# A change to a kernel

A Trainium2 kernel in raw Bass. Each change is traced through the code before it is run; then its result is given, and at the end why.

## The inputs

From the reference program:

~~~python
kernel_name = 'mk_gps_d1_gnn_r16_cf8a9a'
~~~

The reference program's inputs, by name, type and shape:

~~~text
x: float32 [6250, 256]
src: int32 [100000]
dst: int32 [100000]
L0_gnn_W1: float32 [256, 256]
L0_gnn_b1: float32 [256]
L0_gnn_W2: float32 [256, 256]
L0_gnn_b2: float32 [256]
L0_mix_Wq: float32 [256, 256]
L0_mix_Wkv: float32 [512, 256]
L0_mix_Wproj: float32 [256, 256]
L0_mix_bproj: float32 [256]
L0_ffn_Wr: float32 [256, 8]
L0_ffn_br: float32 [8]
L0_ffn_ln_g: float32 [8, 256]
L0_ffn_ln_b: float32 [8, 256]
L0_ffn_W1: float32 [8, 256, 1024]
L0_ffn_b1: float32 [8, 1024]
L0_ffn_W2: float32 [8, 1024, 256]
L0_ffn_b2: float32 [8, 256]
~~~

## The kernel

This version passes the check below. Parts that the changes do not touch are left out, as marked.

~~~python
import concourse.bass as bass
from concourse import mybir
from contextlib import ExitStack
F32 = mybir.dt.float32
F32R = mybir.dt.float32r
I32 = mybir.dt.int32
U16 = mybir.dt.uint16
BF16 = mybir.dt.bfloat16
ALU = mybir.AluOpType
ACT = mybir.ActivationFunctionType
AX = mybir.AxisListType
DVE_ENGINE, PE_ENGINE, SP_ENGINE = mybir.EngineType.DVE, mybir.EngineType.PE, mybir.EngineType.SP
P = 128
N, D, E = 6250, 256, 100000
NT = -(-N // P)
TAIL = N - (NT - 1) * P
ET = -(-E // P)
EPAD = ET * P - E
PAD_DST = 1 << 14
SPI = 17
STEPS = NT * SPI
# ... lines 22 to 25 left out
BLOCKS = NT + STEPS - (ET + NT - 1)
PAIRS = -(-NT // 2)
# ... lines 28 to 31 left out
TURN = 16
BEHIND, FREED_AT = 16, 8
assert ROWS > BEHIND and ROWS & (ROWS - 1) == 0 and PAD_DST + NT < 1 << 16 and BLOCKS * D < 1 << 16 and ET < 1 << 16
HEADS, HD = 8, 32
NX, HID = 8, 1024
KC = D // P
HC = HID // P
TS = 256
# ... lines 40 to 43 left out
assert N <= FAR
# ... lines 45 to 49 left out
O_G = O_B1 + HC
O_B = O_G + KC
O_B2 = O_B + KC
SP_P, SP_W = 125, 800
assert SP_P * SP_W == E
XCH = 7
XIN = NT // XCH
assert NT % XCH == 0
WEIGHTS_AT = 9
LN_EPS = 1e-5
# ... lines 60 to 65 stand in the diff
    sems = {}
    def sem(name):
        if name not in sems:
            sems[name] = nc.alloc_semaphore(name=name)
        return sems[name]
    def retire(*kept):
# ... lines 72 to 76 left out
    def dram(name, shape, dt):
        return nc.dram_tensor(name, shape, dt, kind="Internal").ap()
    def sb(ctx, name, shape, dt=F32):
        return ctx.enter_context(nc.sbuf_tensor(name, shape, dt))
    def banks(ctx, n):
        return [ctx.enter_context(nc.psum_tensor(f"{ctx_name[0]}_bank{i}", [P, 512], F32)) for i in range(n)]
    ctx_name = ["p"]
    tallies = {}
    def link(eng, s, ins):
        tallies[s] = tallies.get(s, 0) + 1
        ins.then_inc(sem(s), 1)
        eng.wait_ge(sem(s), tallies[s])
# ... lines 89 to 95 stand in the diff
    e_dst_rows = e_dst.rearrange("(t p) o -> t (p o)", p=P)
    e_src_rows = e_src.rearrange("(t p) o -> t (p o)", p=P)
    def by_turn(eng, body):
        body(0, 0, True)
        body(1, 1, True)
        with eng.Fori(1, NT // 2) as n:
            body(n * 2, 0, False)
            body(n * 2 + 1, 1, False)
        body(NT - 1, 0, False)
    with whole, nc.allow_non_contiguous_dma("a few columns of one word"):
        node = sb(whole, "node", [P, BLOCKS, D])
        ident = sb(whole, "ident", [P, P])
        ones = sb(whole, "ones", [P, P])
        dis = sb(whole, "dis", [P, BLOCKS])
        valid = sb(whole, "valid", [P, NT])
        w_qkv = sb(whole, "w_qkv", [P, KC, 3 * D])
        w_proj = sb(whole, "w_proj", [P, KC, D])
        w_g = [sb(whole, f"w_g{i}", [P, KC, D]) for i in range(2)]
        b_g = [sb(whole, f"b_g{i}", [P, D]) for i in range(2)]
# ... lines 115 to 121 left out
        acc_ctx = ExitStack()
        acc = sb(acc_ctx, "acc", [P, BLOCKS * D])
        accv = acc[:, :].rearrange("p (t d) -> p t d", d=D)
        xnv = acc[:, 0:NT * DX].rearrange("p (t d) -> p t d", d=DX)
        steps_ctx = ExitStack()
        iota_n = sb(steps_ctx, "iota_n", [P, P])
        dloc = sb(steps_ctx, "dloc", [P, SG * P])
        srcs = sb(steps_ctx, "srcs", [P, ET], I32)
        words = sb(steps_ctx, "words", [3, SG * P, 2], U16)
        ctx_q = sb(steps_ctx, "ctx_q", [P, KC, D])
# ... lines 132 to 137 stand in the diff
        assert GP * 4 >= ET + NT - 1
        pre_ctx = ExitStack()
        first = sb(pre_ctx, "first", [P, SG], I32)
        tile_no = sb(pre_ctx, "tile_no", [P, SG])
        s_no = sb(pre_ctx, "s_no", [P, SG])
        iota_s = sb(pre_ctx, "iota_s", [P, SG * P])
# ... lines 144 to 149 left out
        def first_of_tiles(eng, edges, name):
            mid = edges[P * P:P * P * (SG - 1)].rearrange("(g p w) -> p g w", p=P, w=P)
            end = (ET - 1) * P
            eng.dma_start(first[1:P, 0:1], edges[P:P * P].rearrange("(p w) -> p w", w=P)[:, 0:1]).then_inc(sem(name), 16)
            eng.dma_start(first[:, 1:SG - 1, None], mid[:, :, 0:1]).then_inc(sem(name), 16)
            eng.dma_start(first[0:ET - 1 - (SG - 1) * P, SG - 1:SG],
                          edges[(SG - 1) * P * P:end].rearrange("(p w) -> p w", w=P)[:, 0:1]).then_inc(sem(name), 16)
            eng.dma_start(first[ET - 1 - (SG - 1) * P:ET - (SG - 1) * P, SG - 1:SG],
# ... lines 158 to 162 left out
        with ExitStack() as ph:
# ... lines 164 to 180 left out
            with nc.Block() as block:
                @block.sync
                def _(sp):
                    sp.dma_start(d_pm[:, 0:SP_W], dst.rearrange("(p w) -> p w", w=SP_W)).then_inc(sem("dpm"), 16)
                    sp.wait_ge(sem("edge_mem"), 4)
                    with nc.allow_non_contiguous_dma("one word per row of edges"):
                        sp.dma_start(d_pm[0:SP_P - 1, SP_W:SP_W + 1],
                                     dst.rearrange("(p w) -> p w", w=SP_W)[1:SP_P, 0:1]).then_inc(sem("dpm_next"), 16)
                        first_of_tiles(sp, dst, "first")
                    sp.dma_start(e_dst[0:E, :].rearrange("(a b) o -> a (b o)", a=32),
                                 dst.rearrange("(a b) -> a b", a=32)).then_inc(sem("copy_d"), 16)
                    sp.dma_start(e_dst[E:ET * P, :].rearrange("n o -> o n"), padd[:, :]).then_inc(sem("copy_d"), 16)
                    sp.dma_start(e_src[0:E, :].rearrange("(a b) o -> a (b o)", a=32),
                                 src.rearrange("(a b) -> a b", a=32)).then_inc(sem("copy_s"), 16)
                    sp.dma_start(e_src[E:ET * P, :].rearrange("n o -> o n"), pads[:, :]).then_inc(sem("copy_s"), 16)
                @block.scalar
                def _(a):
                    a.wait_ge(sem("dpm"), 16)
                    load_x(a, 0)
                @block.gpsimd
                def _(pool):
                    pool.memset(ones[:, :], 1.0).then_inc(sem("consts"), 1)
                    pool.memset(ident[:, :], 0.0).then_inc(sem("consts"), 1)
                    pool.memset(onesr[:, :], 1.0).then_inc(sem("consts"), 1)
                    pool.memset(valid[:, :], 1.0).then_inc(sem("consts"), 1)
                    pool.memset(hmask[:, :, :], 1.0).then_inc(sem("consts"), 1)
# ... lines 207 to 217 left out
                    pool.affine_select(out=hmask[:, :, :], in_=hmask[:, :, :], compare_op=ALU.is_ge, fill=0.0, base=0,
                                       pattern=[[P, KC], [-HD, HEADS]], channel_multiplier=1).then_inc(sem("consts"), 1)
# ... lines 220 to 222 left out
                    pool.affine_select(out=hmask[:, :, :], in_=hmask[:, :, :], compare_op=ALU.is_gt, fill=0.0, base=HD,
                                       pattern=[[-P, KC], [HD, HEADS]], channel_multiplier=-1).then_inc(sem("consts"), 1)
                    pool.tensor_copy(ident_b[:, :], ident[:, :]).then_inc(sem("consts"), 1)
# ... lines 226 to 236 left out
                    with pool.If(unordered > 0):
# ... lines 238 to 241 left out
                        with pool.Fori(0, SP_W) as j:
                            pool.tensor_copy(b_i[:, 0:1], rank_i[:, bass.ds(j, 1)]).then_inc(sem("ord_col"), 1)
                            pool.tensor_copy(b_i[:, 1:2], d_pm[:, bass.ds(j, 1)]).then_inc(sem("ord_col"), 1)
                            pool.tensor_copy(b_i[:, 2:3], s_pm[:, bass.ds(j, 1)]).then_inc(sem("ord_col"), 1)
# ... lines 246 to 257 left out
                def _(v):
# ... lines 259 to 262 left out
                    v.memset(zero[:, :], 0.0).then_inc(sem("zeroed"), 1)
# ... lines 264 to 274 left out
                    with v.If(unordered > 0):
# ... lines 276 to 281 left out
                        with v.Fori(0, NT) as b:
# ... lines 283 to 285 left out
                            v.tensor_tensor_scan(scan[:, :], onesr[:, :], mask[:, :], 0.0, ALU.mult, ALU.add).then_inc(sem("ord2"), 1)
# ... lines 287 to 291 left out
                            v.scalar_tensor_tensor(scan[:, :], scan[:, :], shift[:, :], mask[:, :], ALU.add, ALU.mult).then_inc(sem("ord2"), 1)
# ... lines 293 to 299 left out
                def _(t):
                    t.wait_ge(sem("consts"), 15)
                    t.wait_ge(sem("viol"), 1)
                    t.matmul(ps[0][0:1, 0:1], viol[:, :], ones[0:SP_P, 0:1], start=True, stop=True).then_inc(sem("viol_sum"), 1)
                    t.wait_ge(sem("flag"), 1)
                    unordered = t.value_load(flag[0:1, 0:1], min_val=0, max_val=1)
                    with t.If(unordered > 0):
                        with t.Fori(0, NT) as b:
                            t.wait_ge(sem("ord_tot"), b + 1)
                            t.matmul(ps[0][0:SP_P, 0:1], tri[0:SP_P, 0:SP_P], viol[:, :], start=True, stop=True)
                            t.matmul(ps[1][0:SP_P, 0:1], ones[0:SP_P, 0:SP_P], viol[:, :], start=True, stop=True).then_inc(sem("ord_sum"), 1)
# ... lines 311 to 313 left out
        with ExitStack() as ph:
# ... lines 315 to 317 left out
            before = sb(ph, "before", [P, SG, SG * P], BF16)
# ... lines 319 to 350 left out
            def count_out(eng, c, lo, hi, op):
                eng.wait_ge(sem("counted"), c + 1)
                op(cnt_s[:, :, lo:hi], ps[:, lo * SCOL:hi * SCOL].rearrange("q (p c) -> q c p", c=SCOL)
                   ).then_inc(sem(f"cnt_{c}"), 1)
            with nc.Block() as block:
                @block.sync
                def _(sp):
# ... lines 358 to 361 left out
                    sp.dma_start(rows_i[0:ET - full, 1, SG - 1, :], e_src_rows[full:ET, :]).then_inc(sem("rows_s"), 16)
# ... lines 363 to 375 left out
                    sp.dma_start(w_proj[:, :, :], wproj.rearrange("(c p) n -> p c n", p=P)).then_inc(sem("weights"), 16)
                    for i, (w, b) in enumerate(((gw1, gb1), (gw2, gb2))):
                        sp.dma_start(w_g[i][:, :, :], w.rearrange("(c p) n -> p c n", p=P)).then_inc(sem("weights"), 16)
                        sp.dma_start(b_g[i][:, :], b[None, :].to_broadcast([P, D])).then_inc(sem("weights"), 16)
                    sp.dma_start(b_proj[:, :], bproj[None, :].to_broadcast([P, D])).then_inc(sem("weights"), 16)
                    with nc.allow_non_contiguous_dma("small"):
                        sp.dma_start(w_r[:, :, :], wr.rearrange("(c p) n -> p c n", p=P)).then_inc(sem("weights"), 16)
                        sp.dma_start(b_r[:, :], br[None, :].to_broadcast([P, NX])).then_inc(sem("weights"), 16)
                    sp.wait_ge(sem("words"), 16)
                    sp.wait_ge(sem("weights"), 9 * 16)
                    for c in range(XIN):
                        sp.wait_ge(sem("scaled_v"), (c + 1) * len(SCALE_V))
                        sp.wait_ge(sem("scaled_a"), (c + 1) * len(SCALE_A))
                        sp.dma_start(table[0][c * XCH * P:(c + 1) * XCH * P, :].rearrange("(t p) d -> p t d", p=P),
                                     accv[:, c * XCH:(c + 1) * XCH, :]).then_inc(sem("tab0"), 16)
                    sp.wait_ge(sem("tab0"), XIN * 16)
                @block.gpsimd
                def _(pool):
                    pool.wait_ge(sem("copy_d"), 32)
                    for g in range(SG):
                        pool.wait_ge(sem("t_i"), g + 1)
                        at = bass.IndirectOffsetOnAxis(ap=t_i[:, g:g + 1], axis=0)
                        pool.indirect_dma_start(rows_i[:, 0, g, :], None, e_dst_rows, at).then_inc(sem("rows_d"), 16)
                    pool.wait_ge(sem("counted"), 2)
                    pool.memset(acc[:, NT * D:BLOCKS * D], 0.0).then_inc(sem("acc_tail"), 1)
                @block.vector
                def _(v):
# ... lines 403 to 409 left out
                                        ALU.is_ge).then_inc(sem("before"), 1)
# ... lines 411 to 420 left out
                    for k in range(2):
                        v.tensor_scalar(word_i[:, 0, :, k], t_i[:, :], 1.0, None, ALU.add).then_inc(sem("word_i"), 1)
                        v.tensor_scalar(word_i[:, 1, :, k], b_s[:, :], float(D), None, ALU.mult).then_inc(sem("word_i"), 1)
# ... lines 424 to 429 left out
                    for c, n in enumerate(CNT_P):
                        v.wait_ge(sem("b_s2"), c + 1)
                        v.tensor_tensor(bind[0:n, c, :, :], iota_k[0:n, None, :].to_broadcast([n, 4, NT]),
                                        b_s2[0:n, c, :, None].to_broadcast([n, 4, NT]), ALU.is_equal).then_inc(sem("bind"), 1)
# ... lines 434 to 470 left out
                    v.scalar_tensor_tensor(gap[:, :], gap[:, :], float(D) / 4.0, gap[:, :], ALU.mult, ALU.mult).then_inc(sem("gap"), 1)
# ... lines 472 to 474 left out
                    v.tensor_scalar(rstd0[:, :], sq[:, :], 1.0 / D, LN_EPS, ALU.mult, ALU.add).then_inc(sem("var"), 1)
# ... lines 476 to 480 left out
                    v.scalar_tensor_tensor(nmr0[:, :], mean2[:, :], -0.5, rstd0[:, :], ALU.mult, ALU.mult).then_inc(sem("nmr"), 1)
# ... lines 482 to 485 left out
                    v.reciprocal(dis[:, 0:NT], deg[:, :]).then_inc(sem("dis"), 1)
                    v.wait_ge(sem("dis"), 1)
                    v.wait_ge(sem("nmr"), 1)
                    v.tensor_tensor(by_x[:, :], rstd0[:, :], dis[:, 0:NT], ALU.mult).then_inc(sem("by"), 1)
                    v.tensor_tensor(by_1[:, :], nmr0[:, :], dis[:, 0:NT], ALU.mult).then_inc(sem("by"), 1)
# ... lines 491 to 497 left out
                def _(t):
                    for s in range(SG):
                        t.wait_ge(sem("before"), s + 1)
# ... lines 501 to 549 left out
                def _(a):
                    load_x(a, 1)
                    for j, (lo, hi) in enumerate(ROW_COLS):
                        a.wait_ge(sem("z_i"), j + 1)
                        a.activation(dloc[:, lo:hi], ps_dst[:, lo:hi], ACT.Copy).then_inc(sem("dloc"), 1)
                    a.wait_ge(sem("hi_i"), 1)
                    a.activation(hi_b[:, :], hi_i[:, :], ACT.Copy).then_inc(sem("hi_b"), 1)
                    a.wait_ge(sem("rows_s"), 32)
                    n = ET % P
                    a.activation(rows_f[:, 0:SG - 1, :], rows_i[:, 1, 0:SG - 1, :], ACT.Copy).then_inc(sem("rows_f"), 1)
                    a.activation(rows_f[0:n, SG - 1, :], rows_i[0:n, 1, SG - 1, :], ACT.Copy).then_inc(sem("rows_f"), 1)
                    for j, (lo, hi) in enumerate(((0, 4 * P), (4 * P, ET))):
                        a.wait_ge(sem("rows_t"), j + 3)
                        a.activation(srcs[:, lo:hi], ps_src[:, lo:hi], ACT.Copy).then_inc(sem("srcs"), 1)
# ... lines 564 to 572 left out
                    a.activation(deg[:, :], ps_deg, ACT.Sqrt, bias=ones[:, 0:1]).then_inc(sem("std"), 1)
# ... lines 574 to 588 left out
        def steps_until_free(n):
            _, regs = nc.values_load_multi_w_load_instructions(
# ... lines 591 to 593 left out
        def tiles_here(sp, layer):
            until = []
            for n in range(ET):
                sp.wait_ge(sem(f"slot_{n % ROWS}"), (n // ROWS + 1 + layer * -(-(ET - n % ROWS) // ROWS)) * 16)
# ... lines 598 to 610 left out
        def blocks_of(s):
            _, regs = nc.values_load_multi_w_load_instructions(
                words[1:2, s:min(s + LOADED, STEPS), 0], engines=(DVE_ENGINE,), min_val=0, max_val=(BLOCKS - 1) * D,
                skip_runtime_bounds_check_because="a step's tile is one of the step's number or less, by less than the blocks")
            return list(regs)
        def tiles_of(s):
            _, regs = nc.values_load_multi_w_load_instructions(
                words[0:1, s:min(s + LOADED, STEPS), 0], engines=(PE_ENGINE,), min_val=1, max_val=ET,
                skip_runtime_bounds_check_because="a count of tiles, 1 to ET")
            return list(regs)
        def step_add(v, layer, s, block):
            if s > 0:
                v.wait_ge(sem(f"added{layer}"), s)
            to = acc[:, bass.ds(block, D)]
            v.tensor_tensor(to, to, step_bank(s), ALU.add).wait_op(sem(f"summed{layer}"), s + 1, "sem-ge"
                                                                   ).then_inc(sem(f"added{layer}"), 1)
        def step_sum(t, layer, s, here):
            slot = t.snap(here & (ROWS - 1))
            t.to_reg(slot)
            if s < PSB:
                t.wait_ge(sem(f"selected{layer}"), s // FOUR + 1)
            else:
# ... lines 633 to 639 stand in the diff
            for s in range(STEPS):
                if s % LOADED == 1 and s + LOADED - 1 < STEPS:
                    blocks.extend(blocks_of(s + LOADED - 1))
                if s % FOUR == 2 and s + AHEAD < STEPS:
                    four_selects(v, layer, s + AHEAD)
# ... lines 645 to 658 stand in the diff
            return dense(buf[:, bass.ds(t, 1), :])
        with ExitStack() as ph:
            ctx_name[0] = "l0"
            rows = sb(ph, "rows0", [P, ROWS, D])
            rows_flat = rows[:, :, :].rearrange("p r d -> p (r d)")
            sel = sb(ph, "sel0", [P, SELS, P])
            xc = sb(ph, "xc0", [P, D])
            xt = sb(ph, "xt0", [P, KC, P])
            eq = sb(ph, "eq", [P, 2 * D])
            qk = sb(ph, "qk", [P, D])
# ... lines 669 to 678 stand in the diff
                @block.scalar
                def _(a):
                    def one(i, is_first):
                        if not is_first:
                            a.wait_ge(sem("m_xt_ps"), i)
                        a.activation(xc[:, :], tile(node, i), ACT.Identity, scale=rstd0[:, bass.ds(i, 1)],
                                     bias=nmr0[:, bass.ds(i, 1)]).then_inc(sem("m_xc"), 1)
                        a.wait_ge(sem("m_xt_ps"), i + 1)
                        a.activation(xt[:, :, :].rearrange("p c n -> p (c n)"), ps_t[:, 0:KC * P], ACT.Copy
                                     ).then_inc(sem("m_xt"), 1)
                        a.wait_ge(sem("m_qkv"), i + 1)
                        if not is_first:
                            a.wait_ge(sem("m_k"), i)
                        a.activation(eq[:, :], ps_q[:, :], ACT.Exp).then_inc(sem("m_exp"), 1)
                        if not is_first:
                            a.wait_ge(sem("m_kv"), i)
# ... lines 695 to 702 stand in the diff
                            v.wait_ge(sem("m_exp"), i + 1)
                            v.tensor_scalar(eq[:, :], eq[:, :], 1.0, None, ALU.min).then_inc(sem("m_min"), 1)
                            v.wait_ge(sem("m_min"), i + 1)
                            v.wait_ge(sem("m_xt_ps"), i + 1)
                            v.scalar_tensor_tensor(tile(node, i), ps_q[:, 0:D], 0.0, eq[:, 0:D],
                                                   ALU.max, ALU.add).then_inc(sem("m_q"), 1)
                            if not is_first:
# ... lines 710 to 724 stand in the diff
                    t.matmul(ps_c[:, 0:D], zero[:, 0:P], zero[:, 0:D], start=True, stop=False, skip_group_check=True)
                    t.matmul(ps_k[:, 0:KC], zero[:, 0:P], zero[:, 0:KC], start=True, stop=False, skip_group_check=True)
                    def between(i, k):
                        is_first = i == 0
                        if k == 0:
# ... lines 730 to 732 left out
                            for c in range(KC):
                                ins = t.transpose(ps_t[:, c * P:(c + 1) * P], xc[:, c * P:(c + 1) * P], ident[:, :])
                            ins.then_inc(sem("m_xt_ps"), 1)
                        if k == 3:
# ... lines 737 to 740 left out
                            for lo, n, to in ((0, 2 * D, ps_q), (2 * D, D, ps_v)):
                                for c in range(KC):
                                    ins = t.matmul(to[:, 0:n], xt[:, c, :], w_qkv[:, c, lo:lo + n],
                                                   start=(c == 0), stop=(c == KC - 1))
                            ins.then_inc(sem("m_qkv"), 1)
                        if k == 13:
                            t.wait_ge(sem("m_k"), i + 1)
                            t.wait_ge(sem("m_v"), i + 1)
                            for c in range(KC):
                                t.matmul(ps_c[:, c * P:(c + 1) * P], vv[:, c * P:(c + 1) * P], qk[:, c * P:(c + 1) * P],
                                         start=False, stop=False, skip_group_check=True)
# ... lines 752 to 761 stand in the diff
                body(n, n % 2, lambda d: 0 <= n - d < PAIRS)
        def later(eng, name, count, n, d):
            if not isinstance(n, int) or n - d >= 0:
                eng.wait_ge(sem(name), count)
        def pair(buf, n):
            return buf[:, bass.ds(n * 2, 2), :]
        def flat2(ap):
            return ap.rearrange("p h d -> p (h d)")
        def conv_scalar(a, layer, more=None, lag=LAG):
            def scale(n, q):
                later(a, f"c_t{layer}", n - 1, n, 2)
                for h in range(2):
                    a.activation(sc[q][:, h, :], tile(accv, n * 2 + h), ACT.Copy, scale=dis[:, bass.ds(n * 2 + h, 1)]
                                 ).then_inc(sem(f"c_sc{layer}"), 1)
            def body(n, q, has):
                if has(-1):
                    scale(n + 1, 1 - q)
                if has(0):
                    a.wait_ge(sem(f"c_t{layer}"), n + 1)
                    later(a, f"c_m{layer}", n - 1, n, 2)
                    a.activation(aggt[q][:, :], ps_t[q][:, :], ACT.Copy).then_inc(sem(f"c_at{layer}"), 1)
                if has(2):
                    a.wait_ge(sem(f"c_z{layer}"), n - 1)
                    later(a, f"c_h{layer}", n - 3, n, 4)
                    a.activation(ez[q][:, :], zz[q][:, :], ACT.Exp).then_inc(sem(f"c_e{layer}"), 1)
                if more:
                    more(n, q, has)
            scale(0, 0)
            slots(a, body, lag)
        def conv_tensor(t, layer, more=None, lag=LAG):
            def body(n, q, has):
                if has(0):
                    t.wait_ge(sem(f"c_sc{layer}"), n * 2 + 2)
                    later(t, f"c_at{layer}", n - 1, n, 2)
                    for j in range(2 * KC):
                        ins = t.transpose(ps_t[q][:, j * P:(j + 1) * P], flat2(sc[q][:, :, :])[:, j * P:(j + 1) * P], ident[:, :])
                    ins.then_inc(sem(f"c_t{layer}"), 1)
                if has(1):
                    t.wait_ge(sem(f"c_at{layer}"), n)
                    later(t, f"c_z{layer}", n - 2, n, 3)
                    for h in range(2):
                        for c in range(KC):
                            j = h * KC + c
                            ins = t.matmul(ps_z[1 - q][:, h * D:(h + 1) * D], aggt[1 - q][:, j * P:(j + 1) * P],
                                           w_g[layer][:, c, :], start=(c == 0), stop=(c == KC - 1))
                    ins.then_inc(sem(f"c_m{layer}"), 1)
                if more:
                    more(n, q, has)
            slots(t, body, lag)
        def conv_vector(v, layer, n, q, has):
            if has(1):
                v.wait_ge(sem(f"c_m{layer}"), n)
                later(v, f"c_e{layer}", n - 2, n, 3)
                later(v, f"c_h{layer}", n - 2, n, 3)
                v.tensor_tensor(zz[1 - q][:, :].rearrange("p (h d) -> p h d", h=2),
                                ps_z[1 - q][:, :].rearrange("p (h d) -> p h d", h=2),
                                b_g[layer][:, None, :].to_broadcast([P, 2, D]), ALU.add).then_inc(sem(f"c_z{layer}"), 1)
            if has(2):
                v.wait_ge(sem(f"c_e{layer}"), n - 1)
                v.tensor_scalar(ez[q][:, :], ez[q][:, :], 1.0, -1.0, ALU.min, ALU.add).then_inc(sem(f"c_k{layer}"), 1)
                v.wait_ge(sem(f"c_k{layer}"), n - 1)
                later(v, f"c_u{layer}", n - 3, n, 4)
                v.scalar_tensor_tensor(hh[q][:, :], zz[q][:, :], 0.0, ez[q][:, :], ALU.max, ALU.add
                                       ).then_inc(sem(f"c_h{layer}"), 1)
# ... lines 826 to 871 stand in the diff
            rows_flat = rows[:, :, :].rearrange("p r d -> p (r d)")
            sel = sb(ph, "sel1", [P, SELS, P])
            qc = sb(ph, "qc", [P, D])
            qt = sb(ph, "qt", [P, KC, P])
            qdt = sb(ph, "qdt", [P, KC, P])
# ... lines 877 to 882 left out
            bk = banks(ph, PSB + 4)
            step_ps, ps_t, ps_d, ps_t2, ps_o = bk[0:PSB], bk[PSB], bk[PSB + 1], bk[PSB + 2], bk[PSB + 3]
            with nc.Block() as block:
                @block.sync
                def _(sp):
                    tiles_here(sp, 1)
                @block.gpsimd
                def _(pool):
                    gathers(pool, 1, rows)
                @block.scalar
                def _(a):
# ... lines 894 to 904 left out
                    def one(i, is_first):
                        if not is_first:
                            a.wait_ge(sem("a_t"), i)
                        a.activation(qc[:, :], tile(node, i), ACT.Copy).then_inc(sem("a_qc"), 1)
                        if not is_first:
                            a.wait_ge(sem("w_lo"), i)
                            for to, of in ((w_hi, whi), (w_lo, wlo)):
                                a.dma_start(to[:, (i - 1) * SPLIT:i * SPLIT], of[:, :].bitcast(F32)).then_inc(sem("w_st"), 16)
# ... lines 913 to 919 left out
                        a.activation(whi[:, :], wraw[:, :], ACT.Copy).then_inc(sem("w_hi"), 1)
# ... lines 921 to 926 left out
                        a.activation(mixb[:, :], ps_o[:, 0:D], ACT.Copy).then_inc(sem("a_mix"), 1)
# ... lines 928 to 930 left out
                    for to, of in ((w_hi, whi), (w_lo, wlo)):
                        a.dma_start(to[:, (NT - 1) * SPLIT:NT * SPLIT], of[:, :].bitcast(F32)).then_inc(sem("w_st"), 16)
                    a.wait_ge(sem("w_st"), NT * 32)
                @block.vector
                def _(v):
                    def between(i, k):
# ... lines 937 to 966 left out
                def _(t):
                    def between(i, k):
# ... lines 969 to 1000 left out
        with ExitStack() as ph:
            ctx_name[0] = "route"
            work = sb(ph, "work1", [P, 12, 2 * D])
            sc, aggt, zz, ez, hh = conv_views(work)
# ... lines 1005 to 1020 left out
            both = sb(ph, "both", [P, NT])
# ... lines 1022 to 1043 left out
            bk = banks(ph, 7)
            ps_t, ps_z, ps_l, ps_a, ps_b = bk[0:2], bk[2:4], bk[4], bk[5], bk[6]
            ps_xt = (ps_a, ps_b)
            with nc.Block() as block:
                @block.sync
                def _(sp):
                    for c in range(XIN):
                        n = XCH - (c == XIN - 1)
                        sp.wait_ge(sem("c_u1"), -(-(c + 1) * XCH // 2))
                        sp.dma_start(out[c * XCH * P:(c * XCH + n) * P, :].rearrange("(t p) d -> p t d", p=P),
                                     node[:, c * XCH:c * XCH + n, :]).then_inc(sem("f_sums"), 16)
                    sp.dma_start(out[(NT - 1) * P:N, :], node[0:TAIL, NT - 1, :]).then_inc(sem("f_sums"), 16)
                    sp.wait_ge(sem("c_u1"), PAIRS)
                    sp.dma_start(rows_x[0:1, :], acc[0:1, (BLOCKS - 2) * D:(BLOCKS - 2) * D + DX]).then_inc(sem("f_rows"), 16)
                    sp.wait_ge(sem("f_w"), 3)
                    for c in range(XIN):
                        sp.wait_ge(sem("f_xn2"), (c + 1) * XCH)
                        sp.dma_start(rows_x[1 + c * XCH * P:1 + (c + 1) * XCH * P, :].rearrange("(t p) d -> p t d", p=P),
                                     xnv[:, c * XCH:(c + 1) * XCH, :]).then_inc(sem("f_rows"), 16)
                    sp.wait_ge(sem("f_sums"), (XIN + 1) * 16)
                    sp.wait_ge(sem("f_rows"), (XIN + 1) * 16)
                @block.gpsimd
                def _(pool):
# ... lines 1067 to 1090 left out
                    def body(n, q, has):
                        if has(2):
                            pool.wait_ge(sem("c_h1"), n - 1)
                            pool.tensor_tensor(pair(node, n - 2), pair(node, n - 2),
                                               hh[q][:, :].rearrange("p (h d) -> p h d", h=2), ALU.add
                                               ).then_inc(sem("c_u1"), 1)
                    slots(pool, body)
                @block.scalar
                def _(a):
                    def copies(n, q, has):
                        if has(3):
                            a.wait_ge(sem("f_t"), n - 2)
                            later(a, "f_l", n - 4, n, 5)
                            a.activation(xst[1 - q][:, :], ps_xt[1 - q][:, :], ACT.Copy).then_inc(sem("f_at"), 1)
                    conv_scalar(a, 1, copies, 3)
                    a.wait_ge(sem("f_var"), 1)
                    a.activation(rstd[:, :], rstd[:, :], ACT.Sqrt).then_inc(sem("f_std"), 1)
                    a.wait_ge(sem("f_var"), 2)
                    a.activation(both[:, :], both[:, :], ACT.Sqrt).then_inc(sem("f_std"), 1)
                    a.wait_ge(sem("f_nmr"), 1)
                    a.wait_ge(sem("c_u1"), PAIRS)
                    a.wait_ge(sem("f_rows"), 16)
                    for i in range(NT):
                        if i == WEIGHTS_AT:
                            a.wait_ge(sem("f_gap"), 1)
                            a.activation(gap_w[:, :], gap_w[:, :], ACT.Exp).then_inc(sem("f_exp"), 1)
                        a.activation(xnv[:, i, 0:D], node[:, i, :], ACT.Identity, scale=both[:, i:i + 1], bias=nmr[:, i:i + 1]
                                     ).then_inc(sem("f_xn2"), 1)
                @block.tensor
                def _(t):
# ... lines 1121 to 1146 left out
                    for c in range(XIN):
                        t.wait_ge(sem("f_hot"), c * 3 + 3)
                        for k in range(XCH):
                            for j in range(2):
                                ins = t.matmul(ps_z[j][:, 0:SC], lo_hot[c % 2][:, :, j * XCH + k], hi_id[c % 2][:, :, j * XCH + k],
                                               start=(c == 0 and k == 0), stop=(c == XIN - 1 and k == XCH - 1),
                                               skip_group_check=True)
                        ins.then_inc(sem("f_inv"), 1)
                @block.vector
                def _(v):
# ... lines 1157 to 1160 left out
                    def body(n, q, has):
                        conv_vector(v, 1, n, q, has)
                        if has(3):
                            v.wait_ge(sem("c_u1"), n - 2)
                            for h in range(2):
                                v.bn_stats(stat[:, (n - 3) * 2 + h, :], node[:, (n - 3) * 2 + h, :]).then_inc(sem("f_s"), 1)
                    slots(v, body, 3)
                    v.wait_ge(sem("f_s"), 2 * PAIRS)
# ... lines 1169 to 1179 left out
                    v.wait_ge(sem("f_l"), PAIRS)
# ... lines 1181 to 1194 left out
                    v.scalar_tensor_tensor(nmr[:, :], mean, -1.0, both[:, :], ALU.mult, ALU.mult).then_inc(sem("f_nmr"), 1)
# ... lines 1196 to 1209 left out
                    v.tensor_tensor(ec[:, :, :], ea[:, :, :], b8(valid[:, :]), ALU.mult).then_inc(sem("f_m"), 1)
# ... lines 1211 to 1216 left out
                    v.tensor_tensor(xnv[:, :, D + 1], gap_w[:, :], one_w[:, :], ALU.mult).then_inc(sem("f_w"), 1)
# ... lines 1218 to 1231 left out
                    v.tensor_scalar(which_i[:, :], which[:, :], 1.0, float(-1), ALU.mult, ALU.add).then_inc(sem("f_which"), 1)
# ... lines 1233 to 1250 left out
                    for c in range(XIN):
# ... lines 1252 to 1259 left out
                        v.tensor_tensor(hi, hi, every(code_c, SC), ALU.mult).then_inc(sem("f_hot"), 1)
# ... lines 1261 to 1269 left out
        with ExitStack() as ph:
# ... lines 1271 to 1283 left out
            hh = [sb(ph, f"hhi{i}", [P, HC, TS], F32R) for i in range(2)]
            hl = [sb(ph, f"hlo{i}", [P, HC, TS], F32R) for i in range(2)]
            ys = [sb(ph, f"ys{i}", [P, 2, D]) for i in range(2)]
            bk = banks(ph, 5)
# ... lines 1288 to 1301 left out
            with nc.Block() as block:
                @block.sync
                def _(sp):
# ... lines 1305 to 1336 left out
                def _(a):
                    def scaled(n, q, is_first):
# ... lines 1339 to 1342 left out
                        for c in range(KC):
                            a.activation(xe[:, c, :], ps_x[:, c * TS:(c + 1) * TS], ACT.Identity,
                                         scale=vec[q][:, O_G + c:O_G + c + 1], bias=vec[q][:, O_B + c:O_B + c + 1]
                                         ).then_inc(sem("e_xe"), 1)
                    def one(n, q, is_first, is_last):
                        for m in range(HC):
# ... lines 1349 to 1351 left out
                            a.activation(hr[:, m % 4, :], ps_h[m % 4][:, 0:TS], ACT.Gelu,
                                         bias=vec[q][:, O_B1 + m:O_B1 + m + 1]).then_inc(sem("e_g"), 1)
# ... lines 1354 to 1358 left out
                def _(v):
# ... lines 1360 to 1395 left out
                def _(pool):
# ... lines 1397 to 1437 left out
                def _(t):
# ... lines 1439 to 1508 left out
~~~

## The check

Each version is built for the chip and then run in the instruction-level simulator with its race detector on. The run must end, and the outputs must be finite and agree with the reference within bounds. A version can fail by a data race, a semaphore race, a deadlock, NaN or inf, wrong values, a read of memory that it has not written, or a refusal by the build. The simulator fills memory that was never written with NaN and refuses most reads of bytes that still belong to an earlier tile.

## Change 1, to the kernel above

~~~diff
--- before.py
+++ after.py
@@ -60,6 +60,9 @@
 DEN_MIN = 1e-6
 AHEAD = 6
 PSB = 4
+TAIL_AT = ET + PSB - 1
+CLOSE_AT = NT * TURN - 2
+assert CLOSE_AT < TAIL_AT - 2 < STEPS
 assert AHEAD >= PSB + 2 and SELS == 3 * FOUR and STEPS <= SG * P - FOUR
 def gps_layer(nc, x, src, dst, wqkv, wproj, bproj, gw1, gb1, gw2, gb2, wr, br, wide, vectors, out):
     whole = ExitStack()
@@ -89,7 +92,7 @@
     e_dst = dram("edges_dst", [ET * P, 1], I32)
     e_src = dram("edges_src", [ET * P, 1], I32)
     tab_d = dram("step_words", [3, SG * P, 2], U16)
-    table = [dram(f"rows_layer{i}", [n * P, D], F32) for i, n in enumerate((NT, 2 * PAIRS))]
+    table = [dram(f"rows_layer{i}", [n * P, D], F32) for i, n in enumerate((NT, NT))]
     rows_x = dram("rows_x", [1 + NT * P, DX], F32)
     w_hi = dram("w_hi", [P, NT * SPLIT], F32)
     w_lo = dram("w_lo", [P, NT * SPLIT], F32)
@@ -132,6 +135,8 @@
         ks_h = sb(steps_ctx, "ks_h", [P, KC, HEADS])
         hmask = sb(steps_ctx, "hmask", [P, KC, HEADS])
         zero = sb(steps_ctx, "zero", [P, D])
+        ndis = sb(steps_ctx, "ndis", [P, NT])
+        minus = sb(steps_ctx, "minus", [P, 1])
         rstd0 = sb(steps_ctx, "rstd0", [P, NT])
         nmr0 = sb(steps_ctx, "nmr0", [P, NT])
         GP = (STEPS - 1) // 4
@@ -633,7 +638,7 @@
                 t.wait_ge(sem(f"added{layer}"), s - PSB + 1)
             t.matmul(step_bank(s), sel[:, s % SELS, :], rows_flat[:, bass.ds(slot * D, D)], start=True, stop=True
                      ).wait_op(sem(f"here{layer}"), t.to_reg(here), "sem-ge").then_inc(sem(f"summed{layer}"), 1)
-        def vector_steps(v, layer, between):
+        def vector_steps(v, layer, between, tail=None):
             blocks = blocks_of(0)
             for s in range(0, 2 * FOUR, FOUR):
                 four_selects(v, layer, s)
@@ -645,14 +650,62 @@
                 step_add(v, layer, s, blocks[s])
                 if s < NT * TURN:
                     between(s // TURN, s % TURN)
-        def tensor_steps(t, layer, between):
+                if tail and s >= CLOSE_AT:
+                    tail(s - TAIL_AT)
+        def tensor_steps(t, layer, between, tail=None):
             tiles = tiles_of(0)
             for s in range(STEPS):
+                if tail and s >= CLOSE_AT:
+                    tail(s - TAIL_AT)
                 step_sum(t, layer, s, tiles[s])
                 if s % LOADED == 1 and s + LOADED - 1 < STEPS:
                     tiles.extend(tiles_of(s + LOADED - 1))
                 if s < NT * TURN:
                     between(s // TURN, s % TURN)
+        IN_TAIL = STEPS - TAIL_AT
+        def whole_sum(eng, layer, c):
+            eng.wait_ge(sem(f"added{layer}"), ET + c)
+        def tail_tensor(t, layer, k, to_t, to_z, aggt):
+            if 0 <= k - 2 < NT:
+                c = k - 2
+                t.wait_ge(sem(f"c_at{layer}"), c + 1)
+                if c >= 2:
+                    t.wait_ge(sem(f"c_z{layer}"), c - 1)
+                for j in range(KC):
+                    ins = t.matmul(to_z[c % 2][:, 0:D], aggt[:, c % 3, j * P:(j + 1) * P], w_g[layer][:, j, :],
+                                   start=(j == 0), stop=(j == KC - 1))
+                ins.then_inc(sem(f"c_m{layer}"), 1)
+            if 0 <= k < NT:
+                whole_sum(t, layer, k)
+                if k >= 2:
+                    t.wait_ge(sem(f"c_at{layer}"), k - 1)
+                for j in range(KC):
+                    ins = t.transpose(to_t[k % 2][:, j * P:(j + 1) * P], accv[:, k, j * P:(j + 1) * P], ident[:, :])
+                ins.then_inc(sem(f"c_t{layer}"), 1)
+        def tail_copy(a, layer, k, to_t, aggt):
+            if k < NT:
+                a.wait_ge(sem(f"c_t{layer}"), k + 1)
+                if k >= 3:
+                    a.wait_ge(sem(f"c_m{layer}"), k - 2)
+                a.activation(aggt[:, k % 3, :], to_t[k % 2][:, 0:D], ACT.Copy).then_inc(sem(f"c_at{layer}"), 1)
+        def tail_exp(a, layer, c, zz, ez):
+            if 0 <= c < NT:
+                a.wait_ge(sem(f"c_z{layer}"), c + 1)
+                if c >= 2:
+                    a.wait_ge(sem(f"c_h{layer}"), c - 1)
+                a.activation(ez[:, c % 2, :], zz[:, c % 2, :], ACT.Exp, bias=minus[:, 0:1]).then_inc(sem(f"c_e{layer}"), 1)
+        def tail_z(v, layer, c, to_z, zz):
+            if 0 <= c < NT:
+                v.wait_ge(sem(f"c_m{layer}"), c + 1)
+                if c >= 2:
+                    v.wait_ge(sem(f"c_h{layer}"), c - 1)
+                v.scalar_tensor_tensor(zz[:, c % 2, :], to_z[c % 2][:, 0:D], dis[:, c:c + 1], b_g[layer][:, :],
+                                       ALU.mult, ALU.add).then_inc(sem(f"c_z{layer}"), 1)
+        def tail_elu(v, layer, c, to, zz, ez):
+            if 0 <= c < NT:
+                v.wait_ge(sem(f"c_e{layer}"), c + 1)
+                v.scalar_tensor_tensor(to, ez[:, c % 2, :], 1.0, zz[:, c % 2, :], ALU.min, ALU.max
+                                       ).then_inc(sem(f"c_h{layer}"), 1)
         def dense(ap):
             return ap.rearrange("p o d -> p (o d)")
         def tile(buf, t):
@@ -669,10 +722,18 @@
             vv = sb(ph, "vv", [P, D])
             bk = banks(ph, 8)
             step_ps, ps_t, ps_q, ps_v, ps_c, ps_k = bk[0:PSB], bk[PSB], bk[PSB + 1], bk[PSB + 2], bk[PSB + 3], bk[PSB + 3][:, D:]
+            aggt, zz, ez = (sb(ph, f"{n}0", [P, i, D]) for n, i in (("aggt", 3), ("zz", 2), ("ez", 2)))
+            to_t, to_z = (ps_t, ps_q), (ps_v, ps_c)
             with nc.Block() as block:
                 @block.sync
                 def _(sp):
                     tiles_here(sp, 0)
+                    for c in range(0, NT, 2):
+                        n = min(2, NT - c)
+                        sp.wait_ge(sem("c_u0"), c + n)
+                        sp.dma_start(table[1][c * P:(c + n) * P, :].rearrange("(h p) d -> p h d", p=P),
+                                     accv[:, c:c + n, :]).then_inc(sem("tab1"), 16)
+                    sp.wait_ge(sem("tab1"), PAIRS * 16)
                 @block.gpsimd
                 def _(pool):
                     gathers(pool, 0, rows)
@@ -695,8 +756,24 @@
                         a.activation(vv[:, :], ps_v[:, 0:D], ACT.Copy).then_inc(sem("m_v"), 1)
                     for i in range(NT):
                         one(i, i == 0)
+                    a.wait_ge(sem("c_const0"), 3)
+                    for k in range(NT + 3):
+                        tail_copy(a, 0, k, to_t, aggt)
+                        if k == 1:
+                            a.wait_ge(sem("ctx_w"), 1)
+                            a.activation(ctx_q[:, :, :].rearrange("p c o -> p (c o)"), ps_c[:, :], ACT.Copy
+                                         ).then_inc(sem("ctx_s"), 1)
+                        tail_exp(a, 0, k - 2, zz, ez)
+                        if 0 <= k - 3 < NT:
+                            c = k - 3
+                            a.wait_ge(sem("c_h0"), c + 1)
+                            a.activation(accv[:, c, :], accv[:, c, :], ACT.Identity, scale=dis[:, c:c + 1],
+                                         bias=ndis[:, c:c + 1]).then_inc(sem("c_u0"), 1)
                 @block.vector
                 def _(v):
+                    v.tensor_scalar(ndis[:, :], dis[:, 0:NT], -1.0, None, ALU.mult).then_inc(sem("c_const0"), 1)
+                    v.memset(minus[:, :], -1.0).then_inc(sem("c_const0"), 1)
+                    v.tensor_scalar(b_g[0][:, :], b_g[0][:, :], 1.0, None, ALU.add).then_inc(sem("c_const0"), 1)
                     def between(i, k):
                         is_first = i == 0
                         if k == 8:
@@ -710,15 +787,26 @@
                                 v.wait_ge(sem("m_kv"), i)
                             v.scalar_tensor_tensor(qk[:, :], ps_q[:, D:2 * D], 0.0, eq[:, D:2 * D],
                                                    ALU.max, ALU.add).then_inc(sem("m_k"), 1)
-                    vector_steps(v, 0, between)
-                    v.wait_ge(sem("m_closed"), 1)
-                    for c in range(KC):
-                        v.tensor_tensor(ctx_q[:, c, 0:P].rearrange("p (h d) -> p h d", d=HD),
-                                        ps_c[:, c * P:(c + 1) * P].rearrange("p (h d) -> p h d", d=HD),
-                                        hmask[:, c, 4 * c:4 * c + 4, None].to_broadcast([P, 4, HD]), ALU.mult
-                                        ).then_inc(sem("ctx"), 1)
-                        v.tensor_scalar(ks_h[:, c, :], hmask[:, c, :], ps_k[:, c:c + 1], None, ALU.mult
-                                        ).then_inc(sem("ctx"), 1)
+                    def context():
+                        v.wait_ge(sem("m_closed"), 1)
+                        for c in range(KC):
+                            v.tensor_tensor(ctx_q[:, c, 0:P].rearrange("p (h d) -> p h d", d=HD),
+                                            ps_c[:, c * P:(c + 1) * P].rearrange("p (h d) -> p h d", d=HD),
+                                            hmask[:, c, 4 * c:4 * c + 4, None].to_broadcast([P, 4, HD]), ALU.mult
+                                            ).then_inc(sem("ctx"), 1)
+                            v.tensor_scalar(ks_h[:, c, :], hmask[:, c, :], ps_k[:, c:c + 1], None, ALU.mult
+                                            ).then_inc(sem("ctx"), 1)
+                    def tail(k):
+                        if k == CLOSE_AT - TAIL_AT:
+                            context()
+                        if k == 2:
+                            v.wait_ge(sem("c_const0"), 3)
+                        tail_z(v, 0, k - 2, to_z, zz)
+                        if 0 <= k - 3 < NT:
+                            tail_elu(v, 0, k - 3, accv[:, k - 3, :], zz, ez)
+                    vector_steps(v, 0, between, tail)
+                    for k in range(IN_TAIL, NT + 3):
+                        tail(k)
                 @block.tensor
                 def _(t):
                     t.wait_ge(sem("zeroed"), 1)
@@ -752,10 +840,23 @@
                                 ins = t.matmul(ps_k[:, c:c + 1], qk[:, c * P:(c + 1) * P], valid[:, bass.ds(i, 1)],
                                                start=False, stop=False, skip_group_check=True)
                             ins.then_inc(sem("m_kv"), 1)
-                    tensor_steps(t, 0, between)
-                    t.matmul(ps_c[:, 0:D], zero[:, 0:P], zero[:, 0:D], start=False, stop=True, skip_group_check=True)
-                    t.matmul(ps_k[:, 0:KC], zero[:, 0:P], zero[:, 0:KC], start=False, stop=True, skip_group_check=True
-                             ).then_inc(sem("m_closed"), 1)
+                    def tail(k):
+                        if k == CLOSE_AT - TAIL_AT:
+                            t.matmul(ps_c[:, 0:D], zero[:, 0:P], zero[:, 0:D], start=False, stop=True, skip_group_check=True)
+                            t.matmul(ps_k[:, 0:KC], zero[:, 0:P], zero[:, 0:KC], start=False, stop=True, skip_group_check=True
+                                     ).then_inc(sem("m_closed"), 1)
+                        if k == 1:
+                            t.wait_ge(sem("ctx"), 2 * KC)
+                            for c in range(KC):
+                                ins = t.matmul(ps_c[:, c * D:(c + 1) * D], ctx_q[:, c, 0:P], w_proj[:, c, :],
+                                               start=True, stop=True)
+                            ins.then_inc(sem("ctx_w"), 1)
+                        if k == 3:
+                            t.wait_ge(sem("ctx_s"), 1)
+                        tail_tensor(t, 0, k, to_t, to_z, aggt)
+                    tensor_steps(t, 0, between, tail)
+                    for k in range(IN_TAIL, NT + 2):
+                        tail(k)
         LAG = 2
         def slots(eng, body, lag=LAG):
             for n in range(PAIRS + lag):
@@ -826,46 +927,6 @@
         def conv_views(whole_buf):
             part = [whole_buf[:, i, :] for i in range(10)]
             return ([p.rearrange("p (h d) -> p h d", h=2) for p in part[0:2]], part[2:4], part[4:6], part[6:8], part[8:10])
-        with ExitStack() as ph:
-            ctx_name[0] = "c0"
-            work = sb(ph, "work0", [P, 10, 2 * D])
-            sc, aggt, zz, ez, hh = conv_views(work)
-            bk = banks(ph, 5)
-            ps_t, ps_z, ps_m = bk[0:2], bk[2:4], bk[4]
-            with nc.Block() as block:
-                @block.sync
-                def _(sp):
-                    def body(n, q, has):
-                        if has(2):
-                            sp.wait_ge(sem("c_u0"), n - 1)
-                            sp.dma_start(table[1][bass.ds((n - 2) * 2 * P, 2 * P), :].rearrange("(h p) d -> p h d", p=P),
-                                         pair(accv, n - 2)).then_inc(sem("tab1"), 16)
-                    slots(sp, body)
-                    sp.wait_ge(sem("tab1"), PAIRS * 16)
-                @block.gpsimd
-                def _(pool):
-                    def body(n, q, has):
-                        if has(2):
-                            pool.wait_ge(sem("c_h0"), n - 1)
-                            pool.tensor_tensor(pair(accv, n - 2), hh[q][:, :].rearrange("p (h d) -> p h d", h=2),
-                                               dis[:, bass.ds((n - 2) * 2, 2), None].to_broadcast([P, 2, D]), ALU.mult
-                                               ).then_inc(sem("c_u0"), 1)
-                    slots(pool, body)
-                @block.tensor
-                def _(t):
-                    t.wait_ge(sem("ctx"), 2 * KC)
-                    for c in range(KC):
-                        ins = t.matmul(ps_m[:, c * D:(c + 1) * D], ctx_q[:, c, 0:P], w_proj[:, c, :], start=True, stop=True)
-                    ins.then_inc(sem("ctx_w"), 1)
-                    conv_tensor(t, 0)
-                @block.scalar
-                def _(a):
-                    a.wait_ge(sem("ctx_w"), 1)
-                    a.activation(ctx_q[:, :, :].rearrange("p c o -> p (c o)"), ps_m[:, :], ACT.Copy).then_inc(sem("ctx_s"), 1)
-                    conv_scalar(a, 0)
-                @block.vector
-                def _(v):
-                    slots(v, lambda n, q, has: conv_vector(v, 0, n, q, has))
         with ExitStack() as ph:
             ctx_name[0] = "l1"
             rows = sb(ph, "rows1", [P, ROWS, D])
~~~

### Trace

1. Hunks in order.
- Constants TAIL_AT, CLOSE_AT and one assert.
- `table[1]` has NT*P rows instead of 2*PAIRS*P.
- `ndis` [P,NT] and `minus` [P,1] in steps_ctx.
- `vector_steps` and `tensor_steps` take a `tail`, called from s = CLOSE_AT on.
- New `whole_sum`, `tail_tensor`, `tail_copy`, `tail_exp`, `tail_z`, `tail_elu` on semaphores c_t0, c_at0, c_m0, c_z0, c_e0, c_h0.
- Phase l0 gets `aggt` (3 slots), `zz` and `ez` (2 each); `to_t = (ps_t, ps_q)`, `to_z = (ps_v, ps_c)`; the sync stores to table[1].
- Scalar loop over k, ctx_s, c_u0.
- Vector constants on c_const0, `context()`, tail.
- Tensor closing matmuls, context product in ps_c, tail.
- Phase c0 is removed.

2. Numbers. NT=49, ET=782, STEPS=49*17=833, PAIRS=25, TURN=16, PSB=4, BLOCKS=49+833-830=52. TAIL_AT=785, CLOSE_AT=782, IN_TAIL=48. The assert reads 782 < 783 < 833 and holds. The close call has k = -3.

3. Is block c whole when `added0` reaches ET+c? Pairs of edge tile and node block form a staircase: a step on block c has number at most 781+c, so 782+c adds cover it. BLOCKS leaves three spare blocks for three extra steps, which agrees. The largest wait is 782+48=830, and 833 adds occur. The later in-place write by `tail_elu` for c comes after step_add(788+c), and every add waits for all earlier adds. No add returns to block c.

4. Does the tensor queue block the adds it awaits? At s=785+k, `whole_sum` wants 782+k adds; step_sum(785+k) itself wants s-PSB+1 = 782+k. The wait is the same one, met by sums already issued.

5. First tensor trips. s=781: between(48,13) issues the last k·v matmuls. s=782: tail(-3) closes ps_c and ps_k, m_closed=1. Vector after step_add(782) runs `context()`: four increments of ctx. s=785, k=0: transposes into ps_t. s=786, k=1: wait ctx 4, product into all 512 columns of ps_c, ctx_w, then transposes into ps_q. s=787, k=2: c_at 1, matmul c=0 into ps_v. s=788, k=3: ctx_s 1, c_at 2, matmul c=1 into ps_c. Scalar k=1 copies ps_c to ctx_q after waiting c_t 2 and ctx_w 1, both given by tensor k=1. No cycle here.

6. Are the reused banks free? ps_v: `m_v` 49 is awaited at k==13. ps_q columns 0:256 are read by the m_q instruction and the Exp. Tensor awaited `m_k` 49, which vector issues after m_q; vector had awaited m_exp. The Trainium skill's PSUM page calls the VectorE queue strict FIFO. Beyond that, adds issued later on vector are awaited through added0, each chained on its predecessor. ps_t: its last reader is the xt copy, whose m_xt wait before the qkv matmul is in lines 737-740, left out; that matmul reads xt, and `m_k` 49 depends anyway on m_qkv 49, which scalar awaits after issuing the xt copy. The Exp is later than that copy on the scalar FIFO, so the k==13 wait also covers it.

7. The ps_c bank's flags. The closing matmuls have start=False and stop=True; the bits are set from accumulation and zero is added. Each context product is start and stop in one. The second clears bits of the bank, not the first product's data, and nothing accumulates onto that. Later c=1,3,... matmuls start at j=0 and accumulate at j=1 with no other group open there. This respects the zero-region rule of the PSUM page. Whether the group check treats a stop under skip_group_check as a close is not printed.

8. Middle trip, k=20. Tensor (s=805): c=18 waits c_at 19 and c_z 17, so ps_v is clear of z(16). Transposes wait c_at 19, so copy 18 has emptied to_t[0]. Vector z(16) is in tail(18), s=803, before which only sums up to 803 are needed; tensor has issued 804. Scalar copy 18 follows iteration 17, which wants c_z 16 (z(15), vector tail(17)) and c_h 15 (elu 14, tail 17). Vector elu(14) wants c_e 15 from scalar iteration 16. Every demand points to an earlier trip than tensor's k=20.

9. Slots. Copy k waits c_m k-2: matmul k-3 has read aggt slot k%3. z(c) waits c_h c-1: elu(c-2) is done, and it had waited for exp(c-2), so both readers of zz are finished. exp(c) waits c_h c-1 for ez. Matmul c waits c_z c-1 for the bank. All four distances match the sizes 3, 2, 2, 2.

10. Last trips. In the loop k ends at 47 for both engines. Tensor continues 48..50: transpose 48, matmuls to c=48. Vector continues 48..51: z(48) at 50, elu(48) at 51. Scalar runs 0..51: the final scaling is c=48 at 51. c_u0 reaches 49. Sync waits 2, 4, ..., 48, 49: 25 stores, and `PAIRS * 16` = 400 is reached exactly. The last has n=1, rows 48*128 to 49*128, inside the smaller table.

11. Values. zz = dis*(agg·W)+b+1 equals z+1; row scaling commutes with the product. ez = exp(zz-1) = exp(z). min(ez,1) max (z+1): for z>0 it is z+1, for z<0 it is exp(z), since exp(z) ≥ 1+z. That is elu+1. Scaled by dis with bias -dis it gives dis*elu, as the removed pool multiply gave. b_g[0] is raised once, after the weights block ended, and tail_z is its only reader in layer 0.

12. First writers. `ndis`, `minus` and b_g[0] are counted by c_const0; scalar and vector (k==2) wait for 3 before use. `dis` columns are written in an earlier block. Block 49 of acc is no longer rewritten, but the acc_tail memset and the spare steps leave it finite; layer 1's pair 24 reads it without an output row depending on it. rows_x takes block 50, which neither version's conv touches. Table[0] already had NT*P rows; the gather code is left out.

13. Operands. z reads one PSUM input plus SBUF; elu and the scaling stay in SBUF from partition 0. Pool has no PSUM operand. Outputs are 256 fp32 columns, half a bank. Eight banks are still allocated. SBUF grows by 7 KiB and about 200 bytes in l0. With ROWS 32 the visible buffers give roughly 190 KB against about 208 KiB; unseen lines hold the rest, so no exact total is possible.

14. Removed waits. c_sc0, c_k0 and pool's c_u0 disappear with their producers; c_u0 is now produced only by scalar. Vector's old m_closed wait moves into `context()`. ctx_s still ends before the block ends.

15. Weighing. No fault was met. The riskiest new access is the context product and then tail matmuls in ps_c, closed by `t.wait_ge(sem("ctx"), 2 * KC)` and `t.wait_ge(sem("ctx_s"), 1)`; next is the read of accv[k] during the steps, closed by `eng.wait_ge(sem(f"added{layer}"), ET + c)`. Remaining doubt lies in the unseen space total and the group check. The forecast is a pass.

Verdict before the run: it passes the check (chance of passing: 84 in 100).

### Result

The version passed the check. It also gave the right result on a Trainium2 chip.

## Why change 1 passed

A near version failed with a data race:

~~~text
PsumBankConflict: PSUM bank conflict (core 0): Activation READ(l0_bank4) and the earlier PE WRITE(l0_bank4) both use PSUM bank 4, partitions 0-31, and nothing orders them: the earlier instruction is PE instruction #1609 and engine Activation is only synchronized with PE instructions through #1606.
Prior Instruction I-27857 :  PE Matmult out=[dt.float32@l0_bank4_set+384:[[512, 128], [1, 128]]] in=[dt.float32@ident_set:[[128, 128], [1, 128]], dt.float32@acc_set+384:[[13312, 128], [1, 128]]] start_tensor_calc=True stop_tensor_calc=True is_transpose=True tile_size=(128, 128) tile_position=(0, 0)  update:S[c_t0]++1
[cut]
~~~

From that version to this one (the hunks that bear on the fault; 6 others are left out):

~~~diff
--- before.py
+++ after.py
@@ -669,16 +670,16 @@
                 c = k - 2
                 t.wait_ge(sem(f"c_at{layer}"), c + 1)
-                if c >= len(to_z):
-                    t.wait_ge(sem(f"c_z{layer}"), c - len(to_z) + 1)
+                if c >= 2:
+                    t.wait_ge(sem(f"c_z{layer}"), c - 1)
                 for j in range(KC):
-                    ins = t.matmul(to_z[c % len(to_z)], aggt[:, c % 3, j * P:(j + 1) * P], w_g[layer][:, j, :],
+                    ins = t.matmul(to_z[c % 2][:, 0:D], aggt[:, c % 3, j * P:(j + 1) * P], w_g[layer][:, j, :],
                                    start=(j == 0), stop=(j == KC - 1))
                 ins.then_inc(sem(f"c_m{layer}"), 1)
-            if k < NT:
+            if 0 <= k < NT:
                 whole_sum(t, layer, k)
-                if k >= len(to_t):
-                    t.wait_ge(sem(f"c_at{layer}"), k - len(to_t) + 1)
+                if k >= 2:
+                    t.wait_ge(sem(f"c_at{layer}"), k - 1)
                 for j in range(KC):
-                    ins = t.transpose(to_t[k % len(to_t)][:, j * P:(j + 1) * P], accv[:, k, j * P:(j + 1) * P], ident[:, :])
+                    ins = t.transpose(to_t[k % 2][:, j * P:(j + 1) * P], accv[:, k, j * P:(j + 1) * P], ident[:, :])
                 ins.then_inc(sem(f"c_t{layer}"), 1)
         def tail_copy(a, layer, k, to_t, aggt):
@@ -687,5 +688,5 @@
                 if k >= 3:
                     a.wait_ge(sem(f"c_m{layer}"), k - 2)
-                a.activation(aggt[:, k % 3, :], to_t[k % len(to_t)], ACT.Copy).then_inc(sem(f"c_at{layer}"), 1)
+                a.activation(aggt[:, k % 3, :], to_t[k % 2][:, 0:D], ACT.Copy).then_inc(sem(f"c_at{layer}"), 1)
         def tail_exp(a, layer, c, zz, ez):
             if 0 <= c < NT:
@@ -723,6 +724,5 @@
             step_ps, ps_t, ps_q, ps_v, ps_c, ps_k = bk[0:PSB], bk[PSB], bk[PSB + 1], bk[PSB + 2], bk[PSB + 3], bk[PSB + 3][:, D:]
             aggt, zz, ez = (sb(ph, f"{n}0", [P, i, D]) for n, i in (("aggt", 3), ("zz", 2), ("ez", 2)))
-            to_t = (ps_t[:, 0:D], ps_t[:, D:], ps_v[:, 0:D])
-            to_z = (ps_q[:, 0:D], ps_q[:, D:], ps_v[:, D:])
+            to_t, to_z = (ps_t, ps_q), (ps_v, ps_c)
             with nc.Block() as block:
                 @block.sync
@@ -842,9 +842,9 @@
                             ins.then_inc(sem("m_kv"), 1)
                     def tail(k):
-                        if k == 0:
+                        if k == CLOSE_AT - TAIL_AT:
                             t.matmul(ps_c[:, 0:D], zero[:, 0:P], zero[:, 0:D], start=False, stop=True, skip_group_check=True)
                             t.matmul(ps_k[:, 0:KC], zero[:, 0:P], zero[:, 0:KC], start=False, stop=True, skip_group_check=True
                                      ).then_inc(sem("m_closed"), 1)
-                        if k == 8:
+                        if k == 1:
                             t.wait_ge(sem("ctx"), 2 * KC)
                             for c in range(KC):
@@ -852,4 +852,6 @@
                                                start=True, stop=True)
                             ins.then_inc(sem("ctx_w"), 1)
+                        if k == 3:
+                            t.wait_ge(sem("ctx_s"), 1)
                         tail_tensor(t, 0, k, to_t, to_z, aggt)
                     tensor_steps(t, 0, between, tail)
~~~

The likeliest break was two engines in one PSUM bank. The near version set `to_t = (ps_t[:, 0:D], ps_t[:, D:], ps_v[:, 0:D])`, and `ps_t` is `bk[PSB]`, which is l0_bank4. The message names a PE transpose writing l0_bank4+384 from acc+384. That is k=1, j=1: column 256+128. The Activation read is likely the copy of k=0, which waits only for `c_t0` 1. The near wait on `c_at` began at k = `len(to_t)` = 3, so nothing kept transpose 1 away from copy 0. The columns are disjoint but the bank is the same.

The rule is in the message and in the skill's PSUM page: order accesses by bank and quadrant, not by address.

Here `to_t, to_z = (ps_t, ps_q), (ps_v, ps_c)` gives each parity a whole bank. Transpose 1 goes to `ps_q`. Transpose 2 returns to `ps_t` only after `t.wait_ge(sem(f"c_at{layer}"), k - 1)`, so copy 0 is complete. The output banks are held by `t.wait_ge(sem(f"c_z{layer}"), c - 1)`. `ps_c` could join them because the context product moved to k=1 and `t.wait_ge(sem("ctx_s"), 1)` precedes its first tail matmul, at k=3. This version also gave the right result on a chip.

The trace in hindsight. The forecast was right. Steps 8 and 9 decided it: transpose 20 waits for `c_at0` 19, so copy 18 has left its bank. Step 5 closed the handover of `ps_c`. The trace tested bank reuse without stating that halves of one bank would collide.

Step 3 is false in "comes after step_add(788+c)" for c = 45 to 48. The last step is 832 = 788+44, and those four run in `for k in range(IN_TAIL, NT + 3)` after every add, which is safe.

Left-out lines or guesses carried the staircase and spare blocks in step 3, the `m_xt` wait in step 6, the finite block 49 in step 12, and "With ROWS 32" with the 190 KB in step 13. The result settles the space and the group check as far as the build and simulator go.

To carry over. When a drained pipeline is given freed PSUM banks, check each write against the other engine's reads of the whole bank, not just its own columns, and find the completion wait that separates them.
